# A change to a kernel

A Trainium2 kernel in Tile. Each change is traced through the code before it is run; then its result is given, and at the end why.

## The inputs

From the reference program:

~~~python
kernel_name = 'mk_conv_preact_d2_conv_nchw512_ad2af8'
~~~

The reference program's inputs, by name, type and shape:

~~~text
x: float32 [8, 512, 32, 32]
L0_conv_cv1_w: float32 [512, 512, 1, 1]
L0_conv_cv1_bn: float32 [4, 512]
L0_conv_cv2_w: float32 [512, 1024, 1, 1]
L0_conv_cv2_bn: float32 [4, 512]
L0_conv_m_cv1_w: float32 [2, 256, 256, 3, 3]
L0_conv_m_cv1_bn: float32 [2, 4, 256]
L0_conv_m_qkv_w: float32 [2, 768, 256, 1, 1]
L0_conv_m_rw: float32 [2, 1, 4, 64, 1, 32]
L0_conv_m_rh: float32 [2, 1, 4, 64, 32, 1]
L0_conv_m_cv2_w: float32 [2, 256, 256, 1, 1]
L0_conv_m_cv2_bn: float32 [2, 4, 256]
L1_conv_dw_w: float32 [512, 1, 3, 3]
L1_conv_dw_b: float32 [512]
L1_conv_bn1_g: float32 [512]
L1_conv_bn1_b: float32 [512]
L1_conv_bn1_m: float32 [512]
L1_conv_bn1_v: float32 [512]
L1_conv_pw_w: float32 [512, 512, 1, 1]
L1_conv_pw_b: float32 [512]
L1_conv_bn2_g: float32 [512]
L1_conv_bn2_b: float32 [512]
L1_conv_bn2_m: float32 [512]
L1_conv_bn2_v: float32 [512]
~~~

## The kernel

This version passes the check below. Parts that the changes do not touch are left out, as marked.

~~~python
from contextlib import ExitStack
import concourse.bass as bass
import concourse.tile as tile
from concourse import mybir
from concourse._compat import with_exitstack
from concourse.masks import make_identity
F32 = mybir.dt.float32
AF = mybir.ActivationFunctionType
ALU = mybir.AluOpType
AX = mybir.AxisListType
P = 128
B, C, F = 8, 512, 32
HW = F * F
KC = C // P
C2 = 256
HEADS, HD = 4, 64
GROUP = 16
NBN = 24
BN0, BN1, BN2, BN3, BN4, BN5 = 0, 4, 8, 12, 16, 20
V_BN, V_AB, V_DW, V_RW, V_RH = 0, 96, 104, 140, 268
V_N = 396
LIMIT = 1e20
PITCH = F // 4 + 1
NWORK = 10
NRING = 4
@with_exitstack
def fast_kernel(
# ... lines 28 to 40 left out
):
    nc = tc.nc
    const = ctx.enter_context(tc.tile_pool(name="const", bufs=1))
    workp = ctx.enter_context(tc.tile_pool(name="work", bufs=NWORK))
    ringp = ctx.enter_context(tc.tile_pool(name="ring", bufs=NRING))
    dram = ctx.enter_context(tc.tile_pool(name="dram", bufs=1, space=bass.MemoryType.DRAM))
    small = ctx.enter_context(tc.tile_pool(name="small", bufs=4))
    ps_big = ctx.enter_context(tc.tile_pool(name="ps_big", bufs=2, space=bass.MemoryType.PSUM))
    ps_acc = ctx.enter_context(tc.tile_pool(name="ps_acc", bufs=3, space=bass.MemoryType.PSUM))
    ps_mm = ctx.enter_context(tc.tile_pool(name="ps_mm", bufs=1, space=bass.MemoryType.PSUM))
    def const_tile(shape, name):
        return const.tile(shape, F32, tag=name, name=name)
    def work_tile(name):
        return workp.tile([P, HW], F32, tag="work", name=name)
    def big_tile(name):
        return ps_big.tile([P, 2, 512], F32, tag="big", name=name)
    def bank_tile(name):
        return ps_acc.tile([P, 512], F32, tag="acc", name=name)
    pt = [const_tile([P, HW], f"pt{c}") for c in range(KC)]
    xt = [const_tile([P, HW], f"xt{c}") for c in range(KC)]
    h_all = const_tile([P, KC, HW], "ht")
    ht = [h_all[:, c, :] for c in range(KC)]
    def load_chunk(dst, b, c):
        nc.sync.dma_start(dst[c], x[b, c * P : (c + 1) * P, :])
    def load(dst, b):
        for c in range(KC):
            load_chunk(dst, b, c)
    load(pt, 0)
    v_sb = const_tile([P, V_N], "v_sb")
# ... lines 70 to 73 left out
    nc.scalar.dma_start(w1_sb, w1)
    wm2_sb = const_tile([P, 2, 2, C2], "wm2_sb")
    wpw_sb = const_tile([P, KC, C], "wpw_sb")
    y0 = const_tile([P, 2, HW], "y0")
    yp = [const_tile([P, 4, 2, F, PITCH], f"yp{l}") for l in range(2)]
    z = const_tile([P, 2, HW], "z")
    qy = const_tile([P, 2, HW], "qy")
    kr = const_tile([P, 2, HW], "kr")
    vt = const_tile([P, HW // P, C2], "vt")
    u_dram = [
        [dram.tile([P, 2, 3, 2, P], F32, tag=f"u{l}_{i}", name=f"u{l}") for i in range(6)]
        for l in range(2)
    ]
    raw = [[t.rearrange("p a b -> p (a b)")[:, : 6 * C2] for t in (qy, kr, vt)]]
    spare = h_all.rearrange("p a b -> p (a b)")
    raw.append([spare[:, i * 6 * C2 : (i + 1) * 6 * C2] for i in (0, 1, 0)])
    def load_raw(l, dy):
        nc.sync.dma_start(raw[l][dy], wm1[:, l, 3 * dy : 3 * dy + 3])
    for dy in range(3):
        load_raw(0, dy)
    ones = const_tile([P, HD], "ones")
    nc.gpsimd.memset(ones, 1.0)
# ... lines 96 to 101 left out
    bn = v_sb[:, V_BN : V_BN + 4 * NBN].rearrange("p (f n) -> p f n", n=NBN)
    sc = const_tile([P, NBN], "sc")
    bi = const_tile([P, NBN], "bi")
    nc.vector.tensor_scalar(sc[:, :BN4], bn[:, 3, :BN4], 1e-3, None, ALU.add)
    nc.vector.tensor_scalar(sc[:, BN4:], bn[:, 3, BN4:], 1e-5, None, ALU.add)
    nc.gpsimd.tensor_tensor(sc, sc, mhalf, ALU.pow)
    nc.vector.tensor_tensor(sc, sc, bn[:, 0, :], ALU.mult)
    nc.vector.tensor_tensor(bi, bn[:, 2, :], sc, ALU.mult)
    nc.vector.tensor_tensor(bi, bn[:, 1, :], bi, ALU.subtract)
    ab = const_tile([P, 8], "ab")
    nc.vector.tensor_tensor(ab, v_sb[:, V_AB : V_AB + 8], sc[:, BN4:], ALU.mult)
    nc.vector.tensor_tensor(bi[:, BN4:], bi[:, BN4:], ab, ALU.add)
    sc6 = const_tile([P, 4], "sc6")
    nc.vector.tensor_scalar(sc6, sc[:, BN2 : BN2 + 4], -1.0 / 6.0, None, ALU.mult)
    dw = v_sb[:, V_DW : V_DW + 9 * KC].rearrange("p (c t) -> p c t", t=9)
    rw = v_sb[:, V_RW : V_RW + 4 * F].rearrange("p (l m w) -> p l m w", l=2, w=F)
    rh = v_sb[:, V_RH : V_RH + 4 * F].rearrange("p (l m h) -> p l m h", l=2, h=F)
    def act(o, i, func, n):
        nc.scalar.activation(o, i, func, bias=bi[:, n : n + 1], scale=sc[:, n : n + 1])
    def img(ap):
        return ap.rearrange("p (h w) -> p h w", w=F)
    def flat(ps):
        return ps.rearrange("p n f -> p (n f)")
    def by_phase(ap):
        return ap.rearrange("p (h t r) -> p r h t", t=F // 4, r=4)
    def phases(ap):
        return ap.rearrange("p (r h t) -> p r h t", h=F, t=F // 4)
    def rows(ap):
        return ap.rearrange("p (q t) -> p q t", t=F // 4)
    def inner(t, m):
        return t[:, :, m, :, : F // 4]
    def kc2(ap):
        return ap.rearrange("p (m c) -> p m c", m=2)
    def pump(bg, n=1):
        for _ in range(min(n, len(bg))):
            bg.pop(0)()
    PAIRS = ((1, 2), (3, 4), (0, 5))
    def transform_weights(l, dy):
        g = [kc2(raw[l][dy][:, 2 * C2 * t : 2 * C2 * (t + 1)]) for t in range(3)]
        tt, stt = nc.vector.tensor_tensor, nc.vector.scalar_tensor_tensor
        def halves(t):
            return kc2(t[:, : 2 * C2]), kc2(t[:, 2 * C2 :])
        def store(j, t):
            for m in range(2):
                src = t.rearrange("p (i m k o) -> p i m k o", i=2, m=2, k=2)[:, :, m]
                for i in range(2):
                    nc.sync.dma_start(u_dram[l][3 * m + j][:, i, dy], src[:, i])
        def pair0():
            t, (a, _) = work_tile("ustage"), halves(work_tile("wtmp"))
            p, q = halves(t)
            tt(a, g[0], g[2], ALU.add)
            tt(p, a, g[1], ALU.add)
            tt(q, a, g[1], ALU.subtract)
            store(0, t)
        def pair1():
            t, (b, _) = work_tile("ustage"), halves(work_tile("wtmp"))
            p, q = halves(t)
            stt(b, g[2], 4.0, g[0], ALU.mult, ALU.add)
            stt(p, g[1], 2.0, b, ALU.mult, ALU.add)
            stt(q, g[1], -2.0, b, ALU.mult, ALU.add)
            store(1, t)
        def pair2():
            t = work_tile("ustage")
            p, q = halves(t)
            nc.vector.tensor_scalar(p, g[0], 1.5, None, ALU.mult)
            nc.vector.tensor_scalar(q, g[2], 6.0, None, ALU.mult)
            store(2, t)
        return [pair0, pair1, pair2]
    def ring_sources():
        for b in range(B):
            for l in range(2):
                for i in range(6):
                    yield u_dram[l][i].rearrange("p a b c d -> p (a b c d)"), 1536
                yield wqkv[:, l].rearrange("p k o -> p (k o)"), 1536
            for m in range(KC):
                yield w2[:, :, m * P : (m + 1) * P], 1024
    sources = list(ring_sources())
    ring = []
    held = [len(sources) - 7, 0]
    def ring_load(n=1):
        for _ in range(n):
            if len(sources) <= held[0]:
                held[1] += bool(held[0])
                continue
            src = sources.pop(0)
            t = ringp.tile([P, 1536], F32, tag="ring", name="wring")
            o = t[:, : src[1]]
            if src[1] == 1024:
                o = o.rearrange("p (k o) -> p k o", o=P)
            nc.sync.dma_start(o, src[0])
            ring.append(t)
    class Weights:
        def __enter__(self):
            return ring.pop(0)
        def __exit__(self, *_):
            ring_load()
    def group_norm(src, dst, chunks):
        n = len(chunks)
        mv = small.tile([P, n, 2], F32, tag=f"mv{n}", name="mv", bufs=2)
        gm, rs, nb = (
            small.tile([P, n], F32, tag=f"{t}{n}", name=t, bufs=2) for t in ("gm", "rs", "nb")
        )
        def stats(i, c):
            st = small.tile([P, 2, 6], F32, tag="st", name="st")
            for h in range(2):
                nc.vector.bn_stats(st[:, h, :], src[c][:, h * 512 : (h + 1) * 512])
            nc.vector.bn_aggr(mv[:, i, :], st)
        def groups():
            pm = ps_mm.tile([P, 512], F32, tag="mm", name="pm")
            nc.tensor.matmul(pm[:, :n], g_sb, mv[:, :, 0], start=True, stop=True)
            nc.vector.tensor_copy(gm, pm[:, :n])
            d = small.tile([P, n], F32, tag=f"d{n}", name="d", bufs=2)
            nc.vector.tensor_tensor(d, mv[:, :, 0], gm, ALU.subtract)
            nc.vector.tensor_tensor(d, d, d, ALU.mult)
            nc.vector.tensor_tensor(d, d, mv[:, :, 1], ALU.add)
            pv = ps_mm.tile([P, 512], F32, tag="mm", name="pv")
            nc.tensor.matmul(pv[:, :n], g_sb, d, start=True, stop=True)
            nc.vector.tensor_scalar(rs, pv[:, :n], 1e-5, None, ALU.add)
            nc.gpsimd.tensor_tensor(rs, rs, mhalf[:, :n], ALU.pow)
            nc.vector.scalar_tensor_tensor(nb, gm, -1.0, rs, ALU.mult, ALU.mult)
        def apply(i, c):
            nc.scalar.activation(
                dst(c), src[c], AF.Identity, bias=nb[:, i : i + 1], scale=rs[:, i : i + 1]
            )
        work = [lambda i=i, c=c: stats(i, c) for i, c in enumerate(chunks)]
        work.append(groups)
        work += [lambda i=i, c=c: apply(i, c) for i, c in enumerate(chunks)]
        return work
    def layer1_front():
        norm = {}
        def normed(c):
            norm[c] = work_tile("xn")
            return norm[c]
        gn = [group_norm(xt, normed, chunks) for chunks in ((0, 1), (2, 3))]
        work = [gn[0][0], gn[0][1], gn[0][2]]
        for c in range(KC):
            def tap(t, c=c):
                dst, src = img(ht[c]), img(norm[c])
                dy, dx = t // 3 - 1, t % 3 - 1
                o = dst[:, max(0, -dy) : F - max(0, dy), max(0, -dx) : F - max(0, dx)]
                i = src[:, max(0, dy) : F - max(0, -dy), max(0, dx) : F - max(0, -dx)]
                nc.vector.scalar_tensor_tensor(o, i, dw[:, c, t : t + 1], o, ALU.mult, ALU.add)
            def first(c=c):
                nc.vector.tensor_scalar(ht[c], norm[c], dw[:, c, 4:5], None, ALU.mult)
            def last(c=c):
                norm.pop(c)
                act(ht[c], ht[c], AF.Relu, BN4 + c)
                keep = small.tile([P, 1], F32, tag="keep", name="keep")
                nc.vector.tensor_reduce(keep, ht[c], AX.X, ALU.max)
                nc.vector.tensor_scalar(keep, keep, 4.0, None, ALU.is_ge)
                nc.gpsimd.tensor_scalar(ht[c], ht[c], keep, 1.0, ALU.mult, ALU.mult)
# ... lines 253 to 256 left out
            if c == 0:
                work.append(gn[1][0])
            if c == 1:
                work += [gn[1][1], gn[1][2]]
        return work
    def layer1_back(b):
        box = {}
        def half(m, n):
            ps = bank_tile("ps_pw")
            for k in range(KC):
                nc.tensor.matmul(
                    ps,
                    wpw_sb[:, k, m * P : (m + 1) * P],
                    ht[k][:, n * 512 : (n + 1) * 512],
                    start=(k == 0),
                    stop=(k == KC - 1),
                )
            if n == 0:
                box[m] = work_tile("pw")
            w = box[m]
            act(w[:, n * 512 : (n + 1) * 512], ps, AF.Relu, BN5 + m)
            if n == 0:
                return
            keep = small.tile([P, 1], F32, tag="keep2", name="keep2")
            nc.vector.tensor_reduce(keep, w, AX.X, ALU.max)
            nc.vector.tensor_scalar(keep, keep, 1e-3, None, ALU.is_ge)
            nc.vector.scalar_tensor_tensor(xt[m], w, keep, xt[m], ALU.mult, ALU.add)
            nc.sync.dma_start(out[b, m * P : (m + 1) * P, :], xt[m])
        return [lambda m=m, n=n: half(m, n) for m in range(KC) for n in range(2)]
    def cv1(bg, per):
        for m in (2, 3):
            ps = big_tile("ps_cv1")
            for k in range(KC):
                for n in range(2):
                    nc.tensor.matmul(
                        ps[:, n, :],
                        w1_sb[:, k, m * P : (m + 1) * P],
                        pt[k][:, n * 512 : (n + 1) * 512],
                        start=(k == 0),
                        stop=(k == KC - 1),
                    )
            act(inner(yp[0], m - 2), by_phase(flat(ps)), AF.Silu, BN0 + m)
            pump(bg, per)
        def half(m, n):
            ps = bank_tile("ps_y0")
            for k in range(KC):
                nc.tensor.matmul(
                    ps,
                    w1_sb[:, k, m * P : (m + 1) * P],
                    pt[k][:, n * 512 : (n + 1) * 512],
                    start=(k == 0),
                    stop=(k == KC - 1),
                )
            dst = phases(y0[:, m, :])[:, :, n * 16 : n * 16 + 16]
            act(dst, by_phase(ps), AF.Silu, BN0 + m)
        return [lambda m=m, n=n: half(m, n) for m in range(2) for n in range(2)]
    def conv3(l, bg, per):
        yf = yp[l].rearrange("p r k h t -> p (r k h t)")
        def tap(r, off):
            n = 2 * F * PITCH
            a = yf[:, r * n + off : (r + 1) * n + off]
            return a.rearrange("p (q t) -> p q t", t=PITCH)[:, :, : F // 4]
        d = [tap(3, -1), tap(0, 0), tap(1, 0), tap(2, 0), tap(3, 0), tap(0, 1)]
        pairs = [work_tile("v") for _ in PAIRS]
        def plane(p):
            i = [p in pair for pair in PAIRS].index(True)
            h = PAIRS[i].index(p)
            return pairs[i][:, h * 512 : (h + 1) * 512]
        def temps():
            t = work_tile("vtmp")
            return rows(t[:, :512]), rows(t[:, 512:])
        tt, stt = nc.vector.tensor_tensor, nc.vector.scalar_tensor_tensor
        a, b = temps()
        stt(a, d[2], -4.0, d[4], ALU.mult, ALU.add)
        stt(b, d[1], -4.0, d[3], ALU.mult, ALU.add)
        tt(rows(plane(1)), a, b, ALU.add)
        tt(rows(plane(2)), a, b, ALU.subtract)
        c, e = temps()
        tt(c, d[4], d[2], ALU.subtract)
        tt(e, d[3], d[1], ALU.subtract)
        stt(rows(plane(3)), e, 2.0, c, ALU.mult, ALU.add)
        stt(rows(plane(4)), e, -2.0, c, ALU.mult, ALU.add)
        g, h = temps()
        tt(g, d[0], d[2], ALU.subtract)
        tt(h, d[5], d[3], ALU.subtract)
        stt(rows(plane(0)), g, 4.0, c, ALU.mult, ALU.add)
        stt(rows(plane(5)), e, -4.0, h, ALU.mult, ALU.add)
        n8 = F // 4
        for m in range(2):
            ps = big_tile("ps_c3")
            pc = bank_tile("ps_c3e")
            banks = {1: (ps[:, 0, :], 0), 2: (ps[:, 1, :], 0), 3: (ps[:, 0, :], 1)}
            banks |= {4: (ps[:, 1, :], 1), 0: (pc, 0), 5: (pc, 1)}
            for pair in PAIRS:
                with Weights() as wt:
                    u = wt.rearrange("p (i y k o) -> p i y k o", i=2, y=3, k=2)
                    for pi, p in enumerate(pair):
                        bank, half = banks[p]
                        o = bank[:, half * 256 : (half + 1) * 256]
                        v = plane(p)
                        taps = [(1, 0), (1, 1), (0, 0), (0, 1), (2, 0), (2, 1)]
                        for i, (dy, k) in enumerate(taps):
                            to, of = max(0, 1 - dy) * n8, max(0, dy - 1) * n8
                            n = 256 - to - of
                            nc.tensor.matmul(
                                o[:, to : to + n],
                                u[:, pi, dy, k, :],
                                v[:, k * 256 + of : k * 256 + of + n],
                                start=(i == 0),
                                stop=(i == 5),
                            )
                        pump(bg, per)
            cb = work_tile("cb")[:, :512]
            nc.scalar.copy(cb, ps[:, 1, :])
            sd, y = work_tile("sd"), work_tile("y")
            tt(sd[:, :512], ps[:, 0, :], cb, ALU.add)
            tt(sd[:, 512:], ps[:, 0, :], cb, ALU.subtract)
            su, uu, dd, vv = (sd[:, i * 256 : (i + 1) * 256] for i in range(4))
            y4 = y.rearrange("p (r n) -> p r n", r=4)
            stt(y4[:, 0], uu, -0.25, su, ALU.mult, ALU.add)
            stt(y4[:, 3], vv, -2.0, dd, ALU.mult, ALU.add)
            ends = y4[:, 0:4:3]
            tt(ends, ends, pc.rearrange("p (r n) -> p r n", r=2), ALU.subtract)
            stt(y4[:, 1], vv, -0.5, dd, ALU.mult, ALU.add)
            tt(y4[:, 2], su, uu, ALU.subtract)
            n = 2 * l + m
            nc.scalar.activation(
                z[:, m, :],
                y,
                AF.Silu,
                bias=bi[:, BN2 + n : BN2 + n + 1],
                scale=sc6[:, n : n + 1],
            )
    def qkv(l, bg, per):
        with Weights() as wt:
            w = wt.rearrange("p (k o) -> p k o", k=2)
            def products(ms):
                tiles = [big_tile("ps_qk") for _ in ms]
                for k in range(2):
                    for m, ps in zip(ms, tiles):
                        for n in range(2):
                            nc.tensor.matmul(
                                ps[:, n, :],
                                w[:, k, m * P : (m + 1) * P],
                                z[:, k, n * 512 : (n + 1) * 512],
                                start=(k == 0),
                                stop=(k == 1),
                            )
                return tiles
            for m, ps in enumerate(products((2, 3))):
                kk = phases(kr[:, m, :])
                full = [P, 4, F, F // 4]
                col = rw[:, l, m, :].rearrange("p (t r) -> p r t", r=4)
                row = rh[:, l, m, :].unsqueeze(1).unsqueeze(3)
                nc.vector.tensor_tensor(
                    kk, phases(flat(ps)), col.unsqueeze(2).to_broadcast(full), ALU.add
                )
                nc.gpsimd.tensor_tensor(kk, kk, row.to_broadcast(full), ALU.add)
                pump(bg, per)
            for g in range(2):
                ps = ps_big.tile([P, 4, C2], F32, tag="big", name="ps_v")
                for j in range(4):
                    jt = 4 * g + j
                    for k in range(2):
                        nc.tensor.matmul(
                            ps[:, j, :],
                            z[:, k, jt * P : (jt + 1) * P],
                            w[:, k, 2 * C2 : 3 * C2],
                            start=(k == 0),
                            stop=(k == 1),
                        )
                nc.scalar.copy(vt[:, 4 * g : 4 * g + 4, :], ps)
                pump(bg, per)
            for m in range(2):
                (ps,) = products((m,))
                nc.scalar.copy(qy[:, m, :], flat(ps))
                pump(bg, per)
    def attention(fill):
        last = HW // P - 1
        steps = [(m, ih, jt) for m in range(2) for ih in range(2) for jt in range(HW // P)]
        es, sm, accs, rs = {}, {}, {}, {}
        quarters = [(r, c) for c in range(2) for r in range(2)]
        def half(r):
            return slice(r * HD, (r + 1) * HD)
        def scores(s):
            m, ih, jt = steps[s]
            ps = big_tile("ps_s")
            for a, c in quarters:
                j = jt * P + c * HD
                nc.tensor.matmul(
                    ps[half(c), a, :],
                    kr[half(a), m, j : j + HD],
# ... lines 449 to 481 left out
        def sums(s):
            m, ih, _ = steps[s]
            dn = ps_mm.tile([P, 512], F32, tag="mm", name="ps_dn")
            t = sm.pop((m, ih))
            for a in range(2):
                nc.tensor.matmul(dn[half(a), :], ones, t[:, a, :], start=True, stop=True)
            n = rng_used[0]
            rng_used[0] += 2
            r = rs[s] = work_tile("r")
            nc.scalar.activation(r[:, 512:], dn, AF.Copy, accum_out=rng[:, n : n + 1])
            nc.vector.reciprocal(r[:, :512], r[:, 512:])
            return n
        def scale(s, n):
            m, ih, _ = steps[s]
            r = rs.pop(s)
            zz = z[:, m, ih * 512 : (ih + 1) * 512]
            nc.vector.tensor_tensor(zz, zz, r[:, :512], ALU.mult)
            nc.scalar.activation(
                r[:, 512:], r[:, :512], AF.Copy, accum_out=rng[:, n + 1 : n + 2]
            )
        done = []
        for s in range(len(steps) + 2):
            if s < len(steps):
                scores(s)
            if s >= 2:
                values(s - 2)
            if s >= 4 and s - 4 < len(steps) and steps[s - 4][2] == last:
                done.append((s - 4, sums(s - 4)))
            if done and s - done[0][0] >= 8:
                scale(*done.pop(0))
        for d in done:
            scale(*d)
        pump(fill)
        s = len(steps) - 1
        n = sums(s)
        scale(s, n)
        pump(fill)
    def cv2m(l):
        for n in range(2):
            for m in range(2):
                ps = bank_tile("ps_m2")
                for k in range(2):
                    nc.tensor.matmul(
                        ps,
                        wm2_sb[:, l, k, m * P : (m + 1) * P],
                        z[:, k, n * 512 : (n + 1) * 512],
                        start=(k == 0),
                        stop=(k == 1),
                    )
                t = work_tile("m2")[:, :512]
                act(t, ps, AF.Silu, BN3 + 2 * l + m)
                r = slice(2 * n, 2 * n + 2)
                dst = inner(yp[1], m) if l == 0 else phases(qy[:, m, :])
                nc.vector.tensor_tensor(dst[:, r], phases(t), inner(yp[l], m)[:, r], ALU.add)
    def cv2(bg, per):
        def rhs(k, n):
            i, m = k // 2, k % 2
            if i in (1, 2):
                return yp[i - 1][:, 2 * n : 2 * n + 2, m, :, : F // 4]
            return (y0 if i == 0 else qy)[:, m, n * 512 : (n + 1) * 512]
        for m in range(KC):
            ps = big_tile("ps_cv2")
            with Weights() as wt:
                w = wt[:, : 2 * KC * P].rearrange("p (k o) -> p k o", o=P)
                for k in range(2 * KC):
                    for n in range(2):
                        nc.tensor.matmul(
                            ps[:, n, :],
                            w[:, k, :],
# ... lines 551 to 553 left out
                        )
            t = work_tile("c2")
            act(by_phase(t), phases(flat(ps)), AF.Silu, BN1 + m)
            nc.vector.tensor_tensor(xt[m], t, xt[m], ALU.add)
            pump(bg, per[m])
    gn = group_norm(pt, lambda c: pt[c], range(KC))
    pump(gn, len(gn))
    for dy in range(3):
        work = transform_weights(0, dy)
        pump(work, 3)
    ring_load(NRING)
    nc.sync.dma_start(wm2_sb, wm2)
    nc.sync.dma_start(wpw_sb, wpw)
    back = []
    front = [lambda: load_raw(1, 0), lambda: load_raw(1, 1)] + transform_weights(1, 0)
    front += [lambda: load_raw(1, 2)] + transform_weights(1, 1) + transform_weights(1, 2)
    for b in range(B):
        y0_work = cv1(front, 6 if b else 0)
        pump(y0_work, 2)
        conv3(0, front, 1)
        pump(front, len(front))
        if b == 0:
            held[0] = 0
            ring_load(held[1])
        qkv(0, [], 0)
        attention(y0_work)
        cv2m(0)
        pump(back, 2)
        if b + 1 < B:
            load(pt, b + 1)
            front = group_norm(pt, lambda c: pt[c], range(KC))
        conv3(1, [], 0)
        qkv(1, front, 2)
        pump(front, len(front))
        pump(back, 4)
        for c in range(KC - 1):
            load_chunk(xt, b, c)
        attention(back)
        load_chunk(xt, b, KC - 1)
        cv2m(1)
        front = layer1_front()
        cv2(front, (1, 12, 11, 4))
        back = layer1_back(b)
    pump(front, len(front))
    pump(back, len(back))
    nc.vector.tensor_scalar(rng, rng, LIMIT, None, ALU.is_lt)
    oks = small.tile([P, 1], F32, tag="oks", name="oks", bufs=1)
    nc.vector.tensor_reduce(oks, rng, AX.X, ALU.min)
    pk = ps_mm.tile([P, 512], F32, tag="mm", name="pk")
    nc.tensor.matmul(pk[:1, :1], oks, ones[:, :1], start=True, stop=True)
    nc.vector.tensor_scalar(flag, pk[:1, :1], P - 0.5, None, ALU.is_lt)
@with_exitstack
def general_kernel(
# ... lines 607 to 618 left out
):
    nc = tc.nc
    const = ctx.enter_context(tc.tile_pool(name="g_const", bufs=1))
    epool = ctx.enter_context(tc.tile_pool(name="g_epool", bufs=2))
    accp = ctx.enter_context(tc.tile_pool(name="g_accp", bufs=1))
    small = ctx.enter_context(tc.tile_pool(name="g_small", bufs=4))
    ps_big = ctx.enter_context(tc.tile_pool(name="gps_big", bufs=2, space=bass.MemoryType.PSUM))
    ps_t = ctx.enter_context(tc.tile_pool(name="gps_t", bufs=2, space=bass.MemoryType.PSUM))
    ps_mm = ctx.enter_context(tc.tile_pool(name="gps_mm", bufs=2, space=bass.MemoryType.PSUM))
    def const_tile(shape, name):
        return const.tile(shape, F32, tag=name, name=name)
    pt = [const_tile([P, HW], f"pt{c}") for c in range(KC)]
    xt = [const_tile([P, HW], f"xt{c}") for c in range(KC)]
    def load(dst, b):
        for c in range(KC):
            nc.sync.dma_start(dst[c], x[bass.ds(b, 1), c * P : (c + 1) * P, :].rearrange("o c n -> (o c) n"))
    v_sb = const_tile([P, V_N], "v_sb")
    nc.scalar.dma_start(v_sb, vecs)
# ... lines 637 to 640 left out
    wm1_sb = const_tile([P, 2, 9, 2, 2, P], "wm1_sb")
    wqkv_sb = const_tile([P, 2, 2, 3 * C2], "wqkv_sb")
    wm2_sb = const_tile([P, 2, 2, C2], "wm2_sb")
    w2_sb = const_tile([P, 2 * KC, C], "w2_sb")
# ... lines 645 to 660 left out
    qy = const_tile([P, 2, HW], "qy")
    kr = const_tile([P, 2, HW], "kr")
    vt = const_tile([P, HW // P, C2], "vt")
    at = [const_tile([P, 4, 512], f"at{i}") for i in range(2)]
    bn = v_sb[:, V_BN : V_BN + 4 * NBN].rearrange("p (f n) -> p f n", n=NBN)
    sc = const_tile([P, NBN], "sc")
# ... lines 667 to 673 left out
    ab = const_tile([P, 8], "ab")
# ... lines 675 to 679 left out
    def act(o, i, func, n):
        nc.scalar.activation(o, i, func, bias=bi[:, n : n + 1], scale=sc[:, n : n + 1])
    def img(ap):
        return ap.rearrange("p (h w) -> p h w", w=F)
    def flat(ps):
        return ps.rearrange("p n f -> p (n f)")
    def inner(t, m):
        return t[:, m, 1 : F + 1, 1 : F + 1]
    def group_norm(src, dst):
        mv = small.tile([P, KC, 2], F32, tag="mv", name="mv", bufs=2)
        gm = small.tile([P, KC], F32, tag="gm", name="gm", bufs=2)
        rs = small.tile([P, KC], F32, tag="rs", name="rs", bufs=2)
        def stats(c):
            st = small.tile([P, 2, 6], F32, tag="st", name="st")
            for n in range(2):
                nc.vector.bn_stats(st[:, n, :], src[c][:, n * 512 : (n + 1) * 512])
            nc.vector.bn_aggr(mv[:, c, :], st)
        def groups():
            pm = ps_mm.tile([P, 512], F32, tag="mm", name="pm")
            nc.tensor.matmul(pm[:, :KC], g_sb, mv[:, :, 0], start=True, stop=True)
            nc.vector.tensor_copy(gm, pm[:, :KC])
            d = small.tile([P, KC], F32, tag="d", name="d", bufs=2)
            nc.vector.tensor_tensor(d, mv[:, :, 0], gm, ALU.subtract)
            nc.vector.tensor_tensor(d, d, d, ALU.mult)
            nc.vector.tensor_tensor(d, d, mv[:, :, 1], ALU.add)
            pv = ps_mm.tile([P, 512], F32, tag="mm", name="pv")
            nc.tensor.matmul(pv[:, :KC], g_sb, d, start=True, stop=True)
            nc.vector.tensor_scalar(rs, pv[:, :KC], 1e-5, None, ALU.add)
            nc.gpsimd.tensor_tensor(rs, rs, mhalf[:, :KC], ALU.pow)
        def apply(c):
            nc.vector.tensor_scalar(
                dst[c], src[c], gm[:, c : c + 1], rs[:, c : c + 1], ALU.subtract, ALU.mult
            )
        work = [lambda c=c: stats(c) for c in range(KC)]
        work.append(groups)
        work += [lambda c=c: apply(c) for c in range(KC)]
        return work
    def layer1_front():
        work = group_norm(xt, pt)
        for c in range(KC):
            src = img(pt[c])
            acc = accp.tile([P, HW], F32, tag="acc", name="acc")
            dst = img(acc)
            def tap(t, c=c, src=src, dst=dst):
                dy, dx = t // 3 - 1, t % 3 - 1
                o = dst[:, max(0, -dy) : F - max(0, dy), max(0, -dx) : F - max(0, dx)]
                i = src[:, max(0, dy) : F - max(0, -dy), max(0, dx) : F - max(0, -dx)]
                nc.vector.scalar_tensor_tensor(o, i, dw[:, c, t : t + 1], o, ALU.mult, ALU.add)
            def first(c=c, acc=acc):
                nc.vector.tensor_scalar(acc, pt[c], dw[:, c, 4:5], None, ALU.mult)
            def last(c=c, acc=acc):
                act(pt[c], acc, AF.Relu, BN4 + c)
                keep = small.tile([P, 1], F32, tag="keep", name="keep")
                nc.vector.tensor_reduce(keep, pt[c], AX.X, ALU.max)
                nc.vector.tensor_scalar(keep, keep, 4.0, None, ALU.is_ge)
                nc.gpsimd.tensor_scalar(pt[c], pt[c], keep, 1.0, ALU.mult, ALU.mult)
# ... lines 736 to 739 left out
    def layer1_back(b):
        for m in range(KC):
            ps = ps_big.tile([P, 2, 512], F32, tag="big", name="gps_pw")
# ... lines 743 to 752 left out
            keep = small.tile([P, 1], F32, tag="keep2", name="keep2")
# ... lines 754 to 757 left out
    def cv1():
        for m in (2, 3, 0, 1):
            ps = ps_big.tile([P, 2, 512], F32, tag="big", name="gps_cv1")
            for k in range(KC):
                for n in range(2):
                    nc.tensor.matmul(
                        ps[:, n, :],
                        w1_sb[:, k, m * P : (m + 1) * P],
                        pt[k][:, n * 512 : (n + 1) * 512],
                        start=(k == 0),
                        stop=(k == KC - 1),
                    )
            if m < 2:
                act(y0[:, m, :], flat(ps), AF.Silu, BN0 + m)
            else:
                act(inner(yp[0], m - 2), img(flat(ps)), AF.Silu, BN0 + m)
    def conv3(l):
        src = yp[l]
        for m in range(2):
            ps = ps_big.tile([P, 2, 512], F32, tag="big", name="gps_c3")
            for i in range(18):
                t, k = i // 2, i % 2
                dy, dx = t // 3, t % 3
                for n in range(2):
                    nc.tensor.matmul(
                        ps[:, n, :],
                        wm1_sb[:, l, t, m, k, :],
                        src[:, k, dy + 16 * n : dy + 16 * n + 16, dx : dx + F],
                        start=(i == 0),
                        stop=(i == 17),
                    )
            act(z[:, m, :], flat(ps), AF.Silu, BN2 + 2 * l + m)
    def qkv(l):
        for m in range(4):
            ps = ps_big.tile([P, 2, 512], F32, tag="big", name="gps_qk")
            for k in range(2):
                for n in range(2):
                    nc.tensor.matmul(
                        ps[:, n, :],
                        wqkv_sb[:, l, k, m * P : (m + 1) * P],
                        z[:, k, n * 512 : (n + 1) * 512],
                        start=(k == 0),
                        stop=(k == 1),
                    )
            if m < 2:
                nc.scalar.activation(qy[:, m, :], flat(ps), AF.Copy, scale=HD ** -0.5)
            else:
                kk = img(kr[:, m - 2, :])
                nc.vector.tensor_tensor(
                    kk,
                    img(flat(ps)),
                    rw[:, l, m - 2, :].unsqueeze(1).to_broadcast([P, F, F]),
                    ALU.add,
                )
                nc.gpsimd.tensor_tensor(
                    kk, kk, rh[:, l, m - 2, :].unsqueeze(2).to_broadcast([P, F, F]), ALU.add
                )
        for g in range(2):
            ps = ps_big.tile([P, 4, C2], F32, tag="big", name="gps_v")
            for j in range(4):
                jt = 4 * g + j
                for k in range(2):
                    nc.tensor.matmul(
                        ps[:, j, :],
                        z[:, k, jt * P : (jt + 1) * P],
                        wqkv_sb[:, l, k, 2 * C2 : 3 * C2],
                        start=(k == 0),
                        stop=(k == 1),
                    )
            nc.scalar.copy(vt[:, 4 * g : 4 * g + 4, :], ps)
    def attention(work):
        steps = [(h, ib, it) for h in range(HEADS) for ib in range(2) for it in range(4)]
        work = list(work)
        per = -(-len(work) // len(steps)) if work else 0
        probs = {}
        def scores(s):
            h, ib, it = steps[s]
            r0, m, i0 = (h % 2) * HD, h // 2, ib * 512 + it * P
            ps = ps_big.tile([P, 2, 512], F32, tag="big", name="gps_s")
# ... lines 837 to 844 left out
            nmax = small.tile([P, 1], F32, tag="nmax", name="nmax")
            nc.vector.tensor_reduce(nmax, flat(ps), AX.X, ALU.max, negate=True)
            e = epool.tile([P, HW], F32, tag="e", name="e")
            den = small.tile([P, 1], F32, tag="den", name="den")
# ... lines 849 to 852 left out
        def transposes(s):
            it = steps[s][2]
            e = probs.pop(s)
            for half in range(2):
                pt_ = ps_t.tile([P, 4, P], F32, tag="t", name="gps_tr")
# ... lines 858 to 865 left out
        def values(s):
            h, ib, _ = steps[s]
            r0, m = (h % 2) * HD, h // 2
            pv = ps_mm.tile([P, 512], F32, tag="mm", name="gps_av")
# ... lines 870 to 889 left out
    def cv2m(l):
        for m in range(2):
            ps = ps_big.tile([P, 2, 512], F32, tag="big", name="gps_m2")
            for k in range(2):
                for n in range(2):
                    nc.tensor.matmul(
                        ps[:, n, :],
                        wm2_sb[:, l, k, m * P : (m + 1) * P],
                        z[:, k, n * 512 : (n + 1) * 512],
                        start=(k == 0),
                        stop=(k == 1),
                    )
            act(flat(ps), flat(ps), AF.Silu, BN3 + 2 * l + m)
            dst = inner(yp[1], m) if l == 0 else img(qy[:, m, :])
            nc.vector.tensor_tensor(dst, img(flat(ps)), inner(yp[l], m), ALU.add)
    def cv2():
        def rhs(k, n):
            i, m = k // 2, k % 2
            if i in (1, 2):
                return yp[i - 1][:, m, 1 + 16 * n : 17 + 16 * n, 1 : F + 1]
            return (y0 if i == 0 else qy)[:, m, n * 512 : (n + 1) * 512]
        for m in range(KC):
            ps = ps_big.tile([P, 2, 512], F32, tag="big", name="gps_cv2")
# ... lines 913 to 938 left out
def conv_stack_kernel(tc, *args):
    nc = tc.nc
    with tc.tile_pool(name="flagp", bufs=1) as flagp:
        flag = flagp.tile([1, 1], mybir.dt.int32, tag="flag", name="flag")
        fast_kernel(tc, flag, *args)
        again = nc.values_load(flag[0:1, 0:1], min_val=0, max_val=1)
        with tc.If(again > 0):
            general_kernel(tc, *args)
def kernel(**inputs):
# ... lines 948 to 953 left out
    def chunks(v):
        v = v.reshape(v.shape[:-1] + (-1, P))
        return np.moveaxis(v, -1, 0)
    def by_input(w):
        w = np.swapaxes(w, -1, -2)
        w = w.reshape(w.shape[:-2] + (-1, P, w.shape[-1]))
        return np.ascontiguousarray(np.moveaxis(w, -2, 0))
    def cols(v):
        return v.reshape(P, -1)
# ... lines 963 to 993 left out
    for name, v in arrays.items():
        maps[f"in_{name}"] = v
        args.append(nc.dram_tensor(f"in_{name}", v.shape, F32, kind="ExternalInput").ap())
    args.append(nc.dram_tensor("out_0", (B, C, HW), F32, kind="ExternalOutput").ap())
# ... lines 998 to 1002 left out
~~~

## The check

Each version is built for the chip and then run in the instruction-level simulator with its race detector on. The run must end, and the outputs must be finite and agree with the reference within bounds. A version can fail by a data race, a semaphore race, a deadlock, NaN or inf, wrong values, a read of memory that it has not written, or a refusal by the build. The simulator fills memory that was never written with NaN and refuses most reads of bytes that still belong to an earlier tile. Tile gives a tile its slot at its first write; tiles of one tag take their slots in the order in which the code first writes them, while other ready work may be reordered; a deadlock over slots is found when the kernel is built.

## Change 1, to the kernel above

~~~diff
--- before.py
+++ after.py
@@ -21,7 +21,7 @@
 V_N = 396
 LIMIT = 1e20
 PITCH = F // 4 + 1
-NWORK = 10
+NWORK = 11
 NRING = 4
 @with_exitstack
 def fast_kernel(
@@ -57,7 +57,8 @@
     def bank_tile(name):
         return ps_acc.tile([P, 512], F32, tag="acc", name=name)
     pt = [const_tile([P, HW], f"pt{c}") for c in range(KC)]
-    xt = [const_tile([P, HW], f"xt{c}") for c in range(KC)]
+    x_all = const_tile([P, KC, HW], "xt")
+    xt = [x_all[:, c, :] for c in range(KC)]
     h_all = const_tile([P, KC, HW], "ht")
     ht = [h_all[:, c, :] for c in range(KC)]
     def load_chunk(dst, b, c):
@@ -81,12 +82,13 @@
     kr = const_tile([P, 2, HW], "kr")
     vt = const_tile([P, HW // P, C2], "vt")
     u_dram = [
-        [dram.tile([P, 2, 3, 2, P], F32, tag=f"u{l}_{i}", name=f"u{l}") for i in range(6)]
+        [dram.tile([P, 2, 4, 2, P], F32, tag=f"u{l}_{i}", name=f"u{l}") for i in range(6)]
         for l in range(2)
     ]
     raw = [[t.rearrange("p a b -> p (a b)")[:, : 6 * C2] for t in (qy, kr, vt)]]
     spare = h_all.rearrange("p a b -> p (a b)")
-    raw.append([spare[:, i * 6 * C2 : (i + 1) * 6 * C2] for i in (0, 1, 0)])
+    raw.append([spare[:, i * 6 * C2 : (i + 1) * 6 * C2] for i in range(2)])
+    raw[1].append(x_all.rearrange("p a b -> p (a b)")[:, : 6 * C2])
     def load_raw(l, dy):
         nc.sync.dma_start(raw[l][dy], wm1[:, l, 3 * dy : 3 * dy + 3])
     for dy in range(3):
@@ -111,8 +113,8 @@
     ab = const_tile([P, 8], "ab")
     nc.vector.tensor_tensor(ab, v_sb[:, V_AB : V_AB + 8], sc[:, BN4:], ALU.mult)
     nc.vector.tensor_tensor(bi[:, BN4:], bi[:, BN4:], ab, ALU.add)
-    sc6 = const_tile([P, 4], "sc6")
-    nc.vector.tensor_scalar(sc6, sc[:, BN2 : BN2 + 4], -1.0 / 6.0, None, ALU.mult)
+    sc12 = const_tile([P, 4], "sc12")
+    nc.vector.tensor_scalar(sc12, sc[:, BN2 : BN2 + 4], -1.0 / 12.0, None, ALU.mult)
     dw = v_sb[:, V_DW : V_DW + 9 * KC].rearrange("p (c t) -> p c t", t=9)
     rw = v_sb[:, V_RW : V_RW + 4 * F].rearrange("p (l m w) -> p l m w", l=2, w=F)
     rh = v_sb[:, V_RH : V_RH + 4 * F].rearrange("p (l m h) -> p l m h", l=2, h=F)
@@ -136,42 +138,56 @@
         for _ in range(min(n, len(bg))):
             bg.pop(0)()
     PAIRS = ((1, 2), (3, 4), (0, 5))
-    def transform_weights(l, dy):
-        g = [kc2(raw[l][dy][:, 2 * C2 * t : 2 * C2 * (t + 1)]) for t in range(3)]
+    def transform_weights(l):
         tt, stt = nc.vector.tensor_tensor, nc.vector.scalar_tensor_tensor
+        planes = {}
         def halves(t):
             return kc2(t[:, : 2 * C2]), kc2(t[:, 2 * C2 :])
-        def store(j, t):
+        def along_rows(j, dy):
+            g = [kc2(raw[l][dy][:, 2 * C2 * t : 2 * C2 * (t + 1)]) for t in range(3)]
+            t = planes[j, dy] = work_tile("uplane")
+            p, q = halves(t)
+            if j == 2:
+                nc.scalar.mul(p, g[0], 1.5)
+                nc.scalar.mul(q, g[2], 6.0)
+                return
+            a, _ = halves(work_tile("wtmp"))
+            if j == 0:
+                tt(a, g[0], g[2], ALU.add)
+                tt(p, a, g[1], ALU.add)
+                tt(q, a, g[1], ALU.subtract)
+            else:
+                stt(a, g[2], 4.0, g[0], ALU.mult, ALU.add)
+                stt(p, g[1], 2.0, a, ALU.mult, ALU.add)
+                stt(q, g[1], -2.0, a, ALU.mult, ALU.add)
+        def store(j, c, t):
             for m in range(2):
-                src = t.rearrange("p (i m k o) -> p i m k o", i=2, m=2, k=2)[:, :, m]
-                for i in range(2):
-                    nc.sync.dma_start(u_dram[l][3 * m + j][:, i, dy], src[:, i])
-        def pair0():
-            t, (a, _) = work_tile("ustage"), halves(work_tile("wtmp"))
-            p, q = halves(t)
-            tt(a, g[0], g[2], ALU.add)
-            tt(p, a, g[1], ALU.add)
-            tt(q, a, g[1], ALU.subtract)
-            store(0, t)
-        def pair1():
-            t, (b, _) = work_tile("ustage"), halves(work_tile("wtmp"))
-            p, q = halves(t)
-            stt(b, g[2], 4.0, g[0], ALU.mult, ALU.add)
-            stt(p, g[1], 2.0, b, ALU.mult, ALU.add)
-            stt(q, g[1], -2.0, b, ALU.mult, ALU.add)
-            store(1, t)
-        def pair2():
-            t = work_tile("ustage")
-            p, q = halves(t)
-            nc.vector.tensor_scalar(p, g[0], 1.5, None, ALU.mult)
-            nc.vector.tensor_scalar(q, g[2], 6.0, None, ALU.mult)
-            store(2, t)
-        return [pair0, pair1, pair2]
+                src = t.rearrange("p (i m x) -> p i m x", i=2, m=2)[:, :, m]
+                dst = u_dram[l][2 * j + m][:, :, c].rearrange("p i k o -> p i (k o)")
+                nc.sync.dma_start(dst, src)
+        def inner_rows(j):
+            t = work_tile("ucomp")
+            tt(t, planes[j, 0], planes[j, 2], ALU.add)
+            u = work_tile("ucomp")
+            tt(u, t, planes[j, 1], ALU.add)
+            store(j, 1, u)
+            tt(t, t, planes[j, 1], ALU.subtract)
+            store(j, 2, t)
+        def outer_rows(j):
+            for c, dy in ((0, 0), (3, 2)):
+                t = planes.pop((j, dy))
+                nc.scalar.mul(t, t, 2.0)
+                store(j, c, t)
+        work = []
+        for j in range(3):
+            work += [lambda j=j, dy=dy: along_rows(j, dy) for dy in range(3)]
+            work += [lambda j=j: inner_rows(j), lambda j=j: outer_rows(j)]
+        return work
     def ring_sources():
         for b in range(B):
             for l in range(2):
                 for i in range(6):
-                    yield u_dram[l][i].rearrange("p a b c d -> p (a b c d)"), 1536
+                    yield u_dram[l][i].rearrange("p a b c d -> p (a b c d)"), 2048
                 yield wqkv[:, l].rearrange("p k o -> p (k o)"), 1536
             for m in range(KC):
                 yield w2[:, :, m * P : (m + 1) * P], 1024
@@ -184,7 +200,7 @@
                 held[1] += bool(held[0])
                 continue
             src = sources.pop(0)
-            t = ringp.tile([P, 1536], F32, tag="ring", name="wring")
+            t = ringp.tile([P, 2048], F32, tag="ring", name="wring")
             o = t[:, : src[1]]
             if src[1] == 1024:
                 o = o.rearrange("p (k o) -> p k o", o=P)
@@ -310,83 +326,121 @@
             dst = phases(y0[:, m, :])[:, :, n * 16 : n * 16 + 16]
             act(dst, by_phase(ps), AF.Silu, BN0 + m)
         return [lambda m=m, n=n: half(m, n) for m in range(2) for n in range(2)]
-    def conv3(l, bg, per):
+    def conv3(l, fill):
         yf = yp[l].rearrange("p r k h t -> p (r k h t)")
+        tt, stt = nc.vector.tensor_tensor, nc.vector.scalar_tensor_tensor
+        n8 = F // 4
         def tap(r, off):
             n = 2 * F * PITCH
             a = yf[:, r * n + off : (r + 1) * n + off]
-            return a.rearrange("p (q t) -> p q t", t=PITCH)[:, :, : F // 4]
+            return a.rearrange("p (q t) -> p q t", t=PITCH)[:, :, :n8]
         d = [tap(3, -1), tap(0, 0), tap(1, 0), tap(2, 0), tap(3, 0), tap(0, 1)]
-        pairs = [work_tile("v") for _ in PAIRS]
-        def plane(p):
-            i = [p in pair for pair in PAIRS].index(True)
-            h = PAIRS[i].index(p)
-            return pairs[i][:, h * 512 : (h + 1) * 512]
+        keep = {}
         def temps():
             t = work_tile("vtmp")
             return rows(t[:, :512]), rows(t[:, 512:])
-        tt, stt = nc.vector.tensor_tensor, nc.vector.scalar_tensor_tensor
-        a, b = temps()
-        stt(a, d[2], -4.0, d[4], ALU.mult, ALU.add)
-        stt(b, d[1], -4.0, d[3], ALU.mult, ALU.add)
-        tt(rows(plane(1)), a, b, ALU.add)
-        tt(rows(plane(2)), a, b, ALU.subtract)
-        c, e = temps()
-        tt(c, d[4], d[2], ALU.subtract)
-        tt(e, d[3], d[1], ALU.subtract)
-        stt(rows(plane(3)), e, 2.0, c, ALU.mult, ALU.add)
-        stt(rows(plane(4)), e, -2.0, c, ALU.mult, ALU.add)
-        g, h = temps()
-        tt(g, d[0], d[2], ALU.subtract)
-        tt(h, d[5], d[3], ALU.subtract)
-        stt(rows(plane(0)), g, 4.0, c, ALU.mult, ALU.add)
-        stt(rows(plane(5)), e, -4.0, h, ALU.mult, ALU.add)
-        n8 = F // 4
+        comps = [t.rearrange("p a b -> p (a b)") for t in (kr, vt, qy)]
+        def component(j, c):
+            return comps[j][:, c * 512 : (c + 1) * 512]
+        def along_rows(j):
+            pair = work_tile("v")
+            p, q = rows(pair[:, :512]), rows(pair[:, 512:])
+            if j == 0:
+                a, b = temps()
+                stt(a, d[2], -4.0, d[4], ALU.mult, ALU.add)
+                stt(b, d[1], -4.0, d[3], ALU.mult, ALU.add)
+                tt(p, a, b, ALU.add)
+                tt(q, a, b, ALU.subtract)
+            elif j == 1:
+                c, e = keep["ce"] = temps()
+                tt(c, d[4], d[2], ALU.subtract)
+                tt(e, d[3], d[1], ALU.subtract)
+                stt(p, e, 2.0, c, ALU.mult, ALU.add)
+                stt(q, e, -2.0, c, ALU.mult, ALU.add)
+            else:
+                c, e = keep.pop("ce")
+                g, h = temps()
+                tt(g, d[0], d[2], ALU.subtract)
+                tt(h, d[5], d[3], ALU.subtract)
+                stt(p, g, 4.0, c, ALU.mult, ALU.add)
+                stt(q, e, -4.0, h, ALU.mult, ALU.add)
+            return pair
+        def across_rows(j, pair):
+            x = pair.rearrange("p (q i y t) -> p q i y t", q=4, y=2, t=n8)
+            o = [component(j, c).rearrange("p (q i t) -> p q i t", q=4, t=n8) for c in range(4)]
+            tt(o[1], x[:, :, :, 0], x[:, :, :, 1], ALU.add)
+            tt(o[2], x[:, :, :, 1], x[:, :, :, 0], ALU.subtract)
+            last = F // 2 - 1
+            tt(o[0][:, :, 1:], x[:, :, :last, 1], x[:, :, 1:, 1], ALU.subtract)
+            nc.scalar.mul(o[0][:, :, 0], x[:, :, 0, 1], -1.0)
+            tt(o[3][:, :, :last], x[:, :, :last, 0], x[:, :, 1:, 0], ALU.subtract)
+            nc.scalar.copy(o[3][:, :, last], x[:, :, last, 0])
+        def products(j):
+            ps = big_tile("ps_c3")
+            place = {1: 0, 0: 1, 2: 2, 3: 3}
+            with Weights() as wt:
+                u = wt.rearrange("p (i c k o) -> p i c k o", i=2, c=4, k=2)
+                for c in (1, 2, 0, 3):
+                    for i in range(2):
+                        at = place[c] * 256 + i * P
+                        for k in range(2):
+                            nc.tensor.matmul(
+                                flat(ps)[:, at : at + P],
+                                u[:, i, c, k, :],
+                                component(j, c)[:, (2 * i + k) * P : (2 * i + k + 1) * P],
+                                start=(k == 0),
+                                stop=(k == 1),
+                            )
+            return [rows(flat(ps)[:, place[c] * 256 : (place[c] + 1) * 256]) for c in range(4)]
+        def rows_back(ms, dst):
+            c1 = rows(work_tile("c1")[:, :256])
+            nc.scalar.copy(c1, ms[1])
+            o = dst.rearrange("p (q y t) -> p q y t", y=2, t=n8)
+            even, odd = o[:, :, 0], o[:, :, 1]
+            tt(even, ms[2], c1, ALU.add)
+            tt(odd, c1, ms[2], ALU.subtract)
+            tt(even, ms[0], even, ALU.add)
+            tt(odd, odd, ms[3], ALU.subtract)
+        across_rows(0, along_rows(0))
+        across_rows(1, along_rows(1))
+        inner_planes = [work_tile("mid") for _ in range(2)]
+        outer_planes = [work_tile("mid") for _ in range(2)]
         for m in range(2):
-            ps = big_tile("ps_c3")
-            pc = bank_tile("ps_c3e")
-            banks = {1: (ps[:, 0, :], 0), 2: (ps[:, 1, :], 0), 3: (ps[:, 0, :], 1)}
-            banks |= {4: (ps[:, 1, :], 1), 0: (pc, 0), 5: (pc, 1)}
-            for pair in PAIRS:
-                with Weights() as wt:
-                    u = wt.rearrange("p (i y k o) -> p i y k o", i=2, y=3, k=2)
-                    for pi, p in enumerate(pair):
-                        bank, half = banks[p]
-                        o = bank[:, half * 256 : (half + 1) * 256]
-                        v = plane(p)
-                        taps = [(1, 0), (1, 1), (0, 0), (0, 1), (2, 0), (2, 1)]
-                        for i, (dy, k) in enumerate(taps):
-                            to, of = max(0, 1 - dy) * n8, max(0, dy - 1) * n8
-                            n = 256 - to - of
-                            nc.tensor.matmul(
-                                o[:, to : to + n],
-                                u[:, pi, dy, k, :],
-                                v[:, k * 256 + of : k * 256 + of + n],
-                                start=(i == 0),
-                                stop=(i == 5),
-                            )
-                        pump(bg, per)
-            cb = work_tile("cb")[:, :512]
-            nc.scalar.copy(cb, ps[:, 1, :])
+            rows_back(products(0), inner_planes[m][:, :512])
+        across_rows(2, along_rows(2))
+        ys = []
+        for m in range(2):
+            rows_back(products(1), inner_planes[m][:, 512:])
+            ab = inner_planes[m].rearrange("p (j i n) -> p j i n", j=2, i=2)
             sd, y = work_tile("sd"), work_tile("y")
-            tt(sd[:, :512], ps[:, 0, :], cb, ALU.add)
-            tt(sd[:, 512:], ps[:, 0, :], cb, ALU.subtract)
+            tt(sd[:, :512].rearrange("p (j n) -> p j n", j=2), ab[:, :, 0], ab[:, :, 1], ALU.add)
+            tt(
+                sd[:, 512:].rearrange("p (j n) -> p j n", j=2),
+                ab[:, :, 0],
+                ab[:, :, 1],
+                ALU.subtract,
+            )
             su, uu, dd, vv = (sd[:, i * 256 : (i + 1) * 256] for i in range(4))
             y4 = y.rearrange("p (r n) -> p r n", r=4)
             stt(y4[:, 0], uu, -0.25, su, ALU.mult, ALU.add)
             stt(y4[:, 3], vv, -2.0, dd, ALU.mult, ALU.add)
-            ends = y4[:, 0:4:3]
-            tt(ends, ends, pc.rearrange("p (r n) -> p r n", r=2), ALU.subtract)
             stt(y4[:, 1], vv, -0.5, dd, ALU.mult, ALU.add)
             tt(y4[:, 2], su, uu, ALU.subtract)
+            ys.append(y)
+        for m in range(2):
+            pc = outer_planes[m][:, :512]
+            rows_back(products(2), pc)
+            ends = ys[m].rearrange("p (r n) -> p r n", r=4)[:, 0:4:3]
+            tt(ends, ends, pc.rearrange("p (r n) -> p r n", r=2), ALU.subtract)
             n = 2 * l + m
             nc.scalar.activation(
                 z[:, m, :],
-                y,
+                ys[m],
                 AF.Silu,
                 bias=bi[:, BN2 + n : BN2 + n + 1],
-                scale=sc6[:, n : n + 1],
+                scale=sc12[:, n : n + 1],
             )
+        pump(fill, 2)
     def qkv(l, bg, per):
         with Weights() as wt:
             w = wt.rearrange("p (k o) -> p k o", k=2)
@@ -558,34 +612,34 @@
             pump(bg, per[m])
     gn = group_norm(pt, lambda c: pt[c], range(KC))
     pump(gn, len(gn))
-    for dy in range(3):
-        work = transform_weights(0, dy)
-        pump(work, 3)
+    work = transform_weights(0)
+    pump(work, len(work))
     ring_load(NRING)
     nc.sync.dma_start(wm2_sb, wm2)
     nc.sync.dma_start(wpw_sb, wpw)
-    back = []
-    front = [lambda: load_raw(1, 0), lambda: load_raw(1, 1)] + transform_weights(1, 0)
-    front += [lambda: load_raw(1, 2)] + transform_weights(1, 1) + transform_weights(1, 2)
+    back, front = [], []
     for b in range(B):
-        y0_work = cv1(front, 6 if b else 0)
+        y0_work = cv1(front, 5)
         pump(y0_work, 2)
-        conv3(0, front, 1)
-        pump(front, len(front))
+        conv3(0, y0_work)
         if b == 0:
+            for dy in range(3):
+                load_raw(1, dy)
+            work = transform_weights(1)
+            pump(work, len(work))
             held[0] = 0
             ring_load(held[1])
-        qkv(0, [], 0)
-        attention(y0_work)
+        qkv(0, front, 2)
+        pump(front, len(front))
+        attention(back)
         cv2m(0)
         pump(back, 2)
+        conv3(1, back)
         if b + 1 < B:
             load(pt, b + 1)
             front = group_norm(pt, lambda c: pt[c], range(KC))
-        conv3(1, [], 0)
         qkv(1, front, 2)
         pump(front, len(front))
-        pump(back, 4)
         for c in range(KC - 1):
             load_chunk(xt, b, c)
         attention(back)
~~~

### Trace

1. The diff, hunk by hunk.
- `NWORK` 10 to 11: pool `work`, tag `work`, 4 KiB per slot.
- `xt` becomes four views of one const tile `x_all`, tag `xt`, 16 KiB.
- `u_dram` tiles go from `[P, 2, 3, 2, P]` to `[P, 2, 4, 2, P]`; `raw[1][2]` moves from `h_all` to the first 1536 floats of `x_all`.
- `sc6` becomes `sc12`, factor -1/12.
- `transform_weights(l)` is rewritten with `along_rows`, `inner_rows`, `outer_rows`, `store`.
- `ring_sources` yields width 2048 for `u_dram`; the ring tile goes from `[P, 1536]` to `[P, 2048]`.
- `conv3(l, fill)` is rewritten, with components in `kr`, `vt`, `qy` and products in one `big` tile.
- The main loop reorders pumps and moves the layer-1 weight transform after the first `conv3(0, ...)`.

2. Space, in bytes per partition. `pt`, `xt`, `ht` take 49152; `v_sb` 1600 padded; `w1_sb` 8192; `wm2_sb` 4096; `wpw_sb` 8192; `y0` 8192; `yp` 18432; `z`, `qy`, `kr`, `vt` 32768. These make 130624. Small constants (`ones`, `g_sb`, `mhalf`, `rng`, `sc`, `bi`, `ab`, `sc12`) come to about 1.6 KiB, though several shapes are left out. Work is 11 × 4096 = 45056 and the ring 4 × 8192 = 32768. The small pool is about 1.2 KiB. The sum is near 211300 against 208 KiB = 212992, the usable figure that the Trainium skill's SBUF page gives as approximate. It appears to fit, with unseen tiles as the residue.

3. Weight transform. `along_rows` writes `p` and `q` of `planes[j, dy]`; each half is `[P, 2, 256]`, so the tile is (i, m, x) with x = 256. `store` takes `src[:, :, m]` as `[P, 2, 256]`, and its destination `u_dram[l][2 * j + m][:, :, c]` is `[P, 2, 2, 128]`, folded to `[P, 2, 256]`. For each (j, m), c takes 1, 2 from `inner_rows` and 0, 3 from `outer_rows`, so all 2048 floats are written before a ring load reads them. Live work tiles peak at three planes plus two `ucomp` or one `wtmp`. That stays well inside 11.

4. Does the ring order still match consumption? Sources yield i = 0..5, which is (j, m) = (0,0), (0,1), (1,0), (1,1), (2,0), (2,1). `conv3` calls `products(0)` for m = 0, 1, then `products(1)` twice, then `products(2)` twice. The order agrees, and `u = wt.rearrange("p (i c k o) -> p i c k o", i=2, c=4, k=2)` gives o = 128 from 2048.

5. Ring gating at b = 0. `held[0]` is `len(sources) - 7`, so the seven sources poppable are six `u_dram[0]` tiles and `wqkv[:, 0]`. `ring_load(NRING)` takes four; the first three exits of `Weights` take loads 5, 6, 7, and the next three only count in `held[1]`. After `transform_weights(1)`, `held[0] = 0` and `ring_load(3)` restores depth. The layer-1 stores precede those loads in the code. No starvation is seen.

6. `conv3` arithmetic and shapes. `x` splits 1024 as q=4, i=16, y=2, t=8; component views are q=4, i=16, t=8. The four components are odd(i-1)-odd(i), even+odd, odd-even, even-even(i+1), with boundary terms by `nc.scalar.mul` and `nc.scalar.copy`. The weights are 2g0, sum, alternating sum, 2g2; `rows_back` forms m0+m1+m2 and m1-m2-m3. The doubled weights explain -1/12. The values agree with a two-row transform.

7. PSUM in `products`. Place × 256 + i × 128 puts c = 1, 0 in bank 0 and c = 2, 3 in bank 1. Each pair k = 0, 1 is finished before the next `start`, so a later `start` in the same bank clears bits but not data, as the Trainium skill's PSUM page states. Each Vector add in `rows_back` has one PSUM input, the other being `c1` or an SBUF half. Legal.

8. Work slots in `conv3`. The first writes run v and vtmp, v and vtmp (kept through j = 2), two `mid`, `c1`, v and vtmp, then sd and y twice, two more `mid`. At the worst point roughly two inner `mid`, two outer `mid`, two `y` and short-lived temporaries are alive, below 11. The `pw` tile of `back` opens and closes within each two-call pump.

9. Pumps. `y0_work` has four items: two after `cv1`, two by `pump(fill, 2)`. `back` has eight: visible pumps take two in `attention(back)`, two after `cv2m(0)`, two in `conv3(1, back)`, two in the second attention. Six are gone before `load_chunk(xt, b, c)` for c = 0..2, so chunks 0 to 2 are finished. The part of `attention` left out could pump more, but is not needed here.

10. Other consumers of a ring tile. `ring.append(t)` stores the whole tile, not the slice `o`, so every `Weights()` now returns `[P, 2048]`. `cv2` takes `wt[:, : 2 * KC * P]`, 1024 floats, which matches its load. `qkv` has, unchanged, `w = wt.rearrange("p (k o) -> p k o", k=2)`. With 1536 columns this gave o = 768. With 2048 it gives o = 1024, while the loader still writes `wqkv[:, l].rearrange("p k o -> p (k o)"), 1536` densely, with k = 1 at column 768. Does any slice run past 1536?

11. First `qkv(0, front, 2)`, with columns in floats. `products((2, 3))`, k = 0: 256–511, right. For k = 1: 1024 + 256 to 1024 + 511, that is 1280–1535, written but holding the k = 1 value weights instead of the k = 1 key weights. So `kr` is already wrong. In the `ps_v` loop, `w[:, k, 2 * C2 : 3 * C2]` at k = 1 reads 1024 + 512 to 1024 + 767 = 1536–1791. The load of this tile wrote only 0–1535.

12. What lies in 1536–1791? The wqkv tile is the seventh load over four slots, so its slot was used by an earlier `u_dram` ring tile, all 2048 columns of it. Those bytes were never written under the new tile and still belong to the old one. The check's simulator refuses such a read; no schedule changes the column range. Even in a slot never used, the bytes would be unwritten.

13. Ranking. Steps 2 to 9 leave no visible build refusal or slot cycle; the space margin is thin and partly unseen. The wrong key weights of step 11 would only show at the output comparison. The stale read in the value matmul at j = 0, k = 1 of the first `qkv` comes first and is certain. The forecast is a refused read of another tile's bytes.

Verdict before the run: it reads memory that it has not written, or goes out of bounds (chance of passing: 3 in 100).

### Result

The version read memory that it had not written, or went out of bounds.

~~~text
RuntimeError: Attempt to read data for sbuf tensor wring_411 (id: 80) accessed memory that's potentially conflicting with
  - wring_266 (line 203, id: 64)
~~~

## Trying a fix

Steps 10 to 12 found this fault. The new tile, wring_411 (id 80), fits the first wqkv tile, read past column 1535; the conflicting wring_266 (id 64), a tile made at line 203, is the slot's earlier tenant. Cutting the view to its loaded 1536 columns also restores k = 1.

~~~diff
--- before.py
+++ after.py
@@ -444,5 +444,5 @@
     def qkv(l, bg, per):
         with Weights() as wt:
-            w = wt.rearrange("p (k o) -> p k o", k=2)
+            w = wt[:, : 6 * C2].rearrange("p (k o) -> p k o", k=2)
             def products(ms):
                 tiles = [big_tile("ps_qk") for _ in ms]
~~~

With 6 * C2 = 1536 columns, o is 768 again, so k = 1 starts where the load put it and the last value slice ends at 1536. This covers both layers, and cv2 already slices its 1024 columns. No space or slot changes. The remaining risk is a fault that the stop in the first qkv hid: values in the new transform. These recount well, so a pass is likely. Chance of passing: 88 in 100.

The patched version passed the check.

The run confirms that slicing to 1536 columns clears the refused read and gives values within bounds; the patched version was not run on a chip. The patch cures the fault: `k=1` again starts at column 768. It adds no order and gives up nothing of the change. The one line serves both layers, and `cv2` already slices its 1024 columns, so no other printed place needs mending. The count of work slots rested partly on left-out lines of `layer1_front` and `attention`; the build, not the printed code, settles it.

## Why change 1 failed

The deciding rule comes from the code and the check: a read of a ring tile may touch only columns that this tile's own load wrote, split where that load split them. Before the change the ring tile was exactly as wide as the qkv load, so splitting the whole tile gave the right halves. A chip would be harmed too: the code's arithmetic multiplies by value weights in place of the `k=1` key weights and, in the first `qkv`, by convolution weights left by an earlier `u_dram` tile in place of the `k=1` value weights (not run).

The trace in hindsight. The forecast before the run was right, by the right cause. Steps 10 to 12 decided it; their column numbers recount correctly.

Four side claims in step 8 are false. "The first writes run v and vtmp" is reversed: each `along_rows` writes its `vtmp` before its `v`. In program order two inner and two outer `mid` are never alive together, since both inner ones are last read, into `sd`, before the first outer one is written; the bound of 11 still holds. "two `mid`, `c1`" reverses the first writes: `rows_back` writes `c1` before each inner `mid`, so they go c1, mid, c1, mid. "opens and closes within each two-call pump" fails in `attention`, whose two printed `pump(fill)` calls run one item each with `sums` and `scale` between, so `pw` stays open across them. The list of first writes is also incomplete: every later `rows_back` writes one more `c1`.

The wrong key weights of step 11 are the same fault, and the patched version's pass shows no second one behind it. The build found space, which settles step 2's doubt. Step 2 rested partly on left-out shapes, and step 9 left part of `attention` open.

To carry over. When a shared ring tile is widened for one kind of load, check each consumer that reshapes the whole tile: a split such as `k=2` moves with the tile's width, while the narrower loads keep their old layout.
